# A change to a kernel

A Trainium2 kernel in raw Bass. Each change is traced through the code before it is run; then its result is given, and at the end why.

## The inputs

From the reference program:

~~~python
kernel_name = 'mk_audio_tower_d1_tok_aud1d512_r4_2ed2b3'
~~~

The reference program's inputs, by name, type and shape:

~~~text
x: float32 [64, 5000]
L0_tok_weight: float32 [16, 5000, 128]
L0_tok_bias: float32 [16, 128]
L0_tok_mask: float32 [5000, 128]
L0_attn_W_dq: float32 [128, 64]
L0_attn_W_uq: float32 [64, 128]
L0_attn_W_qr: float32 [64, 16]
L0_attn_W_dkv: float32 [128, 85]
L0_attn_W_ukv: float32 [85, 256]
L0_attn_W_kr: float32 [128, 16]
L0_attn_W_o: float32 [128, 128]
L0_attn_q_ln_g: float32 [64]
L0_attn_q_ln_b: float32 [64]
L0_attn_kv_ln_g: float32 [85]
L0_attn_kv_ln_b: float32 [85]
L0_ffn_gate_w: float32 [64, 128]
L0_ffn_w1: float32 [64, 128, 64]
L0_ffn_w3: float32 [64, 128, 64]
L0_ffn_w2: float32 [64, 64, 128]
L0_ffn_sw1: float32 [128, 128]
L0_ffn_sw3: float32 [128, 128]
L0_ffn_sw2: float32 [128, 128]
~~~

## The kernel

This version passes the check below. Parts that the changes do not touch are left out, as marked.

~~~python
import math
from contextlib import ExitStack
from itertools import islice
import numpy as np
import concourse.bass as bass
from concourse import mybir
ALU = mybir.AluOpType
ACT = mybir.ActivationFunctionType
AX = mybir.AxisListType
F32 = mybir.dt.float32
BF16 = mybir.dt.bfloat16
U32 = mybir.dt.uint32
I32 = mybir.dt.int32
P = 128
B, S, G, D = 64, 16, 5000, 128
NCH = 2 * B * (S // 2) // P
GC = G // P
GREM = G - GC * P
UC = GC // 3
UNITS = 6
RING = 2 * UNITS
NH, DH, R = 8, 16, 2
DK = DH + R
QP, KVP, RD = D // 2, 2 * D // 3, D // 8
E, H = 64, 64
SLOTS, SLOTS2 = 64, 32
NCH1 = 5
DIRECT = NCH - 2
ROWS = (E * SLOTS, E * SLOTS2)
PAIRS = E // 2
PG = 4
GROUPS1, GROUPS = ROWS[0] // (PG * P), sum(ROWS) // (PG * P)
# ... lines 33 to 36 left out
LEAD = 3
STORED_FIRST = 4
SCATTERED = {4: (0,), 5: (1,), 6: (2, 3), 7: (4,)}
HELD = 4
POOL_SHARE = (3, 3)
VECTOR_SHARE = (2, 1, 2, 1)
# ... lines 43 to 50 stand in the diff
def EXPERTS(g):
    slots = SLOTS if g < GROUPS1 else SLOTS2
    count = PG * P // slots
    return (g if g < GROUPS1 else g - GROUPS1) * count, count, slots
def X_BANK(i):
    return (0, 3, 4, 6, 0)[i]
# ... lines 57 to 66 left out
def A_BANK(j):
    return {NCH - 2: 0, NCH - 1: 5}.get(j, 6)
# ... lines 69 to 75 left out
def PLACE(g, n):
    slots = EXPERTS(g)[2]
    row, tile = n * slots % P, n * slots // P
    return row, tile, row // H, row % H
def EXPERT(g, n):
    first, _, slots = EXPERTS(g)
    return first + n if slots == SLOTS else first + n // 4 * 4 + n % 2 * 2 + n % 4 // 2
def natural(v):
    return v.rearrange("p (q y x) -> p q x y", y=2, x=2)
def as_round_two(v):
    return v.rearrange("p (q x y) -> p q x y", x=2, y=2)
def shape_constants():
    c = np.zeros((P, C_W), np.float32)
    c[:, C_ID:C_ID + P] = np.eye(P)
# ... lines 90 to 95 stand in the diff
    m = np.zeros((P, M_W + M_SLOTS), np.float32)
    m[:, M_W:] = np.arange(M_SLOTS)
    m[:, M_BEFORE:M_BEFORE + P] = batch[:, None] < batch[None, :]
    m[:, M_UPTO:M_UPTO + P] = batch[:, None] <= batch[None, :]
    m[:, M_SAME:M_SAME + P] = batch[:, None] * 2 + half[:, None] < batch[None, :] * 2 + half[None, :]
    return m
def tower_kernel(nc, x, tok_w, tok_b, tok_mask, W_dq, W_uq, W_qr, W_dkv, W_ukv, W_kr, W_o,
                 q_ln_g, q_ln_b, kv_ln_g, kv_ln_b, gate_w, w1, w3, w2, sw1, sw3, sw2, consts, masks, out):
    with ExitStack() as ctx:
        def sb(name, shape, dt=F32):
            return ctx.enter_context(nc.sbuf_tensor(name, shape, dt))
        def sem(name):
            return ctx.enter_context(nc.semaphore(name))
        xs_dram, ys_dram = ([nc.dram_tensor(f"expert_{name}_{r + 1}", (ROWS[r], D), F32, kind="Internal").ap()
                             for r in range(2)] for name in ("inputs", "outputs"))
        bank = [ctx.enter_context(nc.psum_tensor(f"bank{i}", [P, 512], F32)) for i in range(8)]
# ... lines 112 to 117 left out
        cst = sb("cst", [P, C_W])
        ltri = sb("ltri", [P, P], BF16)
        ones = sb("ones", [P, P], BF16)
        wproj = sb("wproj", [P, QP + KVP])
# ... lines 122 to 124 left out
        woT = sb("woT", [P, D])
# ... lines 126 to 131 left out
        shift = sb("shift", [P, 2])
        offset = sb("offset", [P, 2])
        hres = sb("hres", [P, NCH, D])
        xf = sb("xf", [P, NCH, D])
        xfT = sb("xfT", [P, NCH * P])
        xnT = sb("xnT", [P, P])
# ... lines 138 to 143 stand in the diff
        cqT = sb("cqT", [P, P])
        ckvT = sb("ckvT", [P, P])
        kcat = sb("kcat", [P, S, NH, DK])
        vcat = sb("vcat", [P, D, S])
        qcat = sb("qcat", [P, NH, DK])
        prod = sb("prod", [P, S * NH * DK])
        sc = sb("sc", [P, S * NH])
        mx = sb("mx", [P, 3, NH])
        o = sb("o", [P, D])
        top = sb("top", [P, NCH, 8])
        topi = sb("topi", [P, NCH, 8], U32)
        ew = sb("ew", [P, 3, NCH, 2])
        wts = sb("wts", [P, NCH, 2])
        msel = sb("msel", [P, NCH, E], BF16)
# ... lines 158 to 167 stand in the diff
        xs = ring_view(0, sum(ROWS) * D // P).rearrange("p (i d) -> p i d", d=D)
        ys = ring_view(6144, sum(ROWS) * D // P).rearrange("p (i d) -> p i d", d=D)
        yg = ring_view(12288, 2 * NCH * D).rearrange("p (i d) -> p i d", d=D)
        xsT = [ring_view(14336 + 512 * i, 512) for i in range(2)]
        hT = [ring_view(15360 + 256 * i, 256) for i in range(2)]
        sil = [ring_view(16384 + 256 * i, 256).rearrange("p (i h) -> p i h", h=H) for i in range(2)]
# ... lines 174 to 182 left out
        wo, gw, mrem = hres[:, NCH - 1, :], hres[:, NCH - 2, :], hres[:, NCH - 3, :]
        xn = qkn[:, 0:D]
        rjunk = prod[:, M_SLOTS:M_SLOTS + 2 * E].rearrange("p (k e) -> p k e", k=2)
        m_in = ring_view(0, M_W)
        m_bf = ring_view(512, M_W // 2).bitcast(BF16)
        sel_bf = ring_view(1024, NCH * E // 2).bitcast(BF16).rearrange("p (j e) -> p j e", e=E)
        pick = ring_view(1536, E)
        gates = ring_view(2048, NCH * E).rearrange("p (j e) -> p j e", e=E)
        f_sil = ring_view(3072, 2 * H).rearrange("p (a h) -> p a h", h=H)
# ... lines 192 to 199 stand in the diff
            return bank[A_BANK(j)][:, P:P + D]
        more = [bank[1][:, 0:2 * D], bank[1][:, 2 * D:4 * D], bank[4][:]]
        query = bank[3][:, C_QKV:C_QKV + D].rearrange("p (h d) -> p h d", d=DH)
        query_rope = bank[3][:, C_QKV + D:C_QKV + D + RD].rearrange("p (r h) -> p h r", r=R)
        ident = cst[:, C_ID:C_ID + P]
        iota = cst[:, C_IOTA:C_IOTA + E]
        s_x, s_cst, s_rem, s_mrem = sem("x_in"), sem("cst_in"), sem("rem_in"), sem("mrem_in")
        s_pw, s_qw, s_tw, s_sw = sem("proj_w_in"), sem("qkv_w_in"), sem("turned_w_in"), sem("shared_w_in")
# ... lines 208 to 213 left out
        s_xTp, s_xTs, s_wTp, s_wT, s_rope = (sem("x_transposed"), sem("xT_copied"), sem("w_transposed"),
                                             sem("wT_copied"), sem("rope_turned"))
        s_masked, s_pmask, s_remm, s_tok = sem("piece_masked"), sem("unit_masked_pool"), sem("rem_masked"), sem("third_summed")
        s_held = sem("mask_held")
        s_hres = sem("h_kept")
# ... lines 219 to 224 stand in the diff
        s_prod, s_v = sem("keys_times_query"), sem("values")
        s_sc, s_p, s_o, s_oT, s_oTs, s_att = (sem("scores"), sem("probs"), sem("heads"), sem("o_transposed"),
                                              sem("oT_copied"), sem("attended"))
        s_xf, s_xfT, s_xfTs, s_gate = sem("xf"), sem("xf_transposed"), sem("xfT_copied"), sem("gate_logits")
        s_sel, s_rank, s_slot, s_scat = (sem("selected"), sem("ranked"), sem("slots"),
                                                  [sem("scattered_1"), sem("scattered_2")])
        s_top, s_exp, s_gidx = sem("top2"), sem("top2_exp"), sem("gather_slots")
# ... lines 232 to 256 left out
        def _(sp):
            for j in range(NCH):
                for q in range(UNITS):
# ... lines 260 to 273 left out
                    if j == 1 and q == UNITS - 1:
                        sp.dma_start(wproj[:, 0:QP], W_dq).then_inc(s_pw, 16)
                        sp.dma_start(wproj[:, QP:QP + KVP], W_dkv).then_inc(s_pw, 16)
                        sp.dma_start(rope_in[:, 0, :], W_kr).then_inc(s_pw, 16)
                        sp.dma_start(rope_in[0:QP, 1, :], W_qr).then_inc(s_pw, 16)
                        sp.dma_start(wuq[0:QP, :], W_uq).then_inc(s_qw, 16)
                        sp.dma_start(wukv[0:KVP, :], W_ukv).then_inc(s_qw, 16)
                        for i, (v, n) in enumerate(((q_ln_g, QP), (q_ln_b, QP), (kv_ln_g, KVP), (kv_ln_b, KVP))):
# ... lines 282 to 306 left out
            sp.wait_ge(s_scat[0], 16 * 2 * NCH1)
# ... lines 308 to 317 left out
            sp.wait_ge(s_scat[1], 16 * 2 * (NCH - 1 - NCH1))
# ... lines 319 to 339 left out
        def _(pool):
# ... lines 341 to 343 left out
            pool.affine_select(out=ltri[:], in_=ones[:], pattern=[[1, P]], compare_op=ALU.is_ge, fill=0.0,
                               base=-1, channel_multiplier=-1).then_inc(s_ltri, 1)
            pool.wait_ge(s_pool, 1)
            def root(s_var, n, a, b, s_rstd):
                pool.wait_ge(s_var, n)
                pool.tensor_tensor(rstd[:, a:b], mv[:, a:b, 1], half[:, 0:b - a], ALU.pow).then_inc(s_rstd, 1)
            pieces = iter([(j, q) for j in range(NCH) for q in range(UNITS)])
            def mask_pieces(n):
                for j, q in islice(pieces, n):
# ... lines 353 to 356 left out
                    pool.tensor_tensor(unit(j, q, SPLIT(q // 2), UC), unit(j, q, SPLIT(q // 2), UC), mask[:, (m + SPLIT(q // 2)) * D:(m + UC) * D],
                                       ALU.mult).then_inc(s_pmask, 1)
            def root_h(j):
                root(s_var_h, j + 1, 0, 1, s_rstd_h)
            def root_qk(j):
                root(s_var_qk, j + 1, 1, 3, s_rstd_qk)
            def root_h2(j):
                root(s_var_h2, j + 1, 3, 4, s_rstd_h2)
            def scatter(j):
                if j == 0:
                    pool.wait_ge(s_zero[0], 32)
                if j == NCH1:
                    pool.wait_ge(s_zero[1], 16)
                pool.wait_ge(s_slot, j + 1)
                for k in range(2):
                    pool.indirect_dma_start(
                        out=xs_dram[j // NCH1], out_offset=bass.IndirectOffsetOnAxis(ap=s_idx[:, j, k:k + 1], axis=0),
                        in_=xf[:, j, :], in_offset=None, bounds_check=ROWS[j // NCH1] - 1, oob_is_err=False).then_inc(s_scat[j // NCH1], 16)
# ... lines 375 to 386 left out
            def mid(g):
# ... lines 388 to 390 left out
                pool.tensor_tensor(hm[g % 2], sil[g % 2], gt[g % 2], ALU.mult).then_inc(s_hm, 1)
# ... lines 392 to 405 left out
            mid(5)
            mid(6)
            mid(7)
            def gather(j):
                r = j // NCH1
# ... lines 411 to 425 stand in the diff
        @block.scalar
        def _(act):
            act.dma_start(cst[:], consts).then_inc(s_cst, 16)
            def hold_mask(t):
                act.wait_ge(s_mask[t], 16)
                act.copy(bank[MASK_BANK(t)][:], mask[:, t * UC * D:(t * UC + HELD) * D]).then_inc(s_held, 1)
            hold_mask(0)
            hold_mask(1)
            for i in range(5):
                act.wait_ge(s_xTp, i + 1)
                w = min(8, GC - 8 * i) * B
                act.copy(xT[:, 512 * i:512 * i + w], bank[X_BANK(i)][:, 0:w]).then_inc(s_xTs, 1)
            act.wait_ge(s_onesx, 1)
            act.copy(xrem[0:GREM, :], bank[X_BANK(4)][0:GREM, 448:512]).then_inc(s_xTs, 1)
            hold_mask(2)
            act.wait_ge(s_xTs, 6)
            for t in range(3):
                last = act.copy(more[t], mask[:, (t * UC + HELD) * D:(t * UC + SPLIT(t)) * D])
            last.then_inc(s_held, 1)
            def keep_h(j):
                act.wait_ge(s_tok, 3 * j + 3)
                act.copy(hres[:, j, :], bank[0][:, 0:D]).then_inc(s_hres, 1)
            offsets = [0]
            def norm(out, v, i):
                act.mul(offset[:, i:i + 1], shift[:, i:i + 1], rstd[:, 3 * i:3 * i + 1]).then_inc(s_off, 1)
                offsets[0] += 1
                act.wait_ge(s_off, offsets[0])
                return act.activation(out, v, ACT.Identity, bias=offset[:, i:i + 1], scale=rstd[:, 3 * i:3 * i + 1])
            def norm_h(j):
                act.wait_ge(s_rstd_h, j + 1)
                if j >= 1:
                    act.wait_ge(s_qkT, j)
# ... lines 458 to 464 stand in the diff
            def copy_qkv(j):
                turned_qk(j)
                heads_k(j)
                heads_v(j)
            def turned_qk(j):
                act.wait_ge(s_qkT, j + 1)
                act.activation(cqT[0:QP, :], bank[3][0:QP, 0:P], ACT.Identity, bias=lnp[0:QP, 1:2], scale=lnp[0:QP, 0:1])
                act.activation(ckvT[0:KVP, :], bank[3][0:KVP, P:2 * P], ACT.Identity,
                               bias=lnp[0:KVP, 3:4], scale=lnp[0:KVP, 2:3]).then_inc(s_qkTs, 1)
            def heads_k(j):
                act.wait_ge(s_qkv, j + 1)
                act.copy(kcat[:, 2 * j:2 * j + 2, :, DH:DK].rearrange("p a h r -> p a r h"),
                         bank[3][:, C_QKV + D + RD:C_QKV + D + 3 * RD].rearrange("p (a r h) -> p a r h", a=2, r=R))
                if j >= DIRECT:
                    act.copy(qcat[:, :, 0:DH], query)
                    act.copy(qcat[:, :, DH:DK], query_rope)
                act.copy(kcat[:, 2 * j:2 * j + 2, :, 0:DH],
                         bank[3][:, 0:2 * D].rearrange("p (a h d) -> p a h d", a=2, d=DH)).then_inc(s_kv, 1)
            def heads_v(j):
                act.wait_ge(s_v, j + 1)
                act.copy(vcat[:, :, 2 * j:2 * j + 2].rearrange("p f a -> p a f"),
                         bank[3][:, 0:2 * D].rearrange("p (a f) -> p a f", a=2)).then_inc(s_kv, 1)
            def probs(j):
                n = 2 * j + 2
                act.wait_ge(s_sc, j + 1)
                act.activation(raw(j), sc[:, 0:n * NH], ACT.Exp, scale=SCALE).then_inc(s_p, 1)
            def copy_oT(j):
                act.wait_ge(s_oT, j + 1)
                act.copy(oT[:], bank[A_BANK(j)][:, 0:P]).then_inc(s_oTs, 1)
            def copy_xfT(j):
                act.wait_ge(s_xfT, j + 1)
                act.copy(xfT[:, P * j:P * j + P], bank[A_BANK(j)][:, 256:384]).then_inc(s_xfTs, 1)
            for c in range(NCH):
# ... lines 498 to 500 left out
                if c == 2:
                    act.wait_ge(s_wTp, 1)
                    act.copy(woT[:], bank[6][:, 0:D]).then_inc(s_wT, 1)
                    act.copy(gwT[:], bank[6][:, D:D + E])
                    act.copy(as_round_two(gwT2[:]), natural(bank[6][:, D:D + E])).then_inc(s_wT, 1)
# ... lines 506 to 509 left out
                    for i in range(2):
                        act.dma_start(xs_dram[0].rearrange("(p r) d -> p (r d)", p=P)[:, 2048 * i:2048 * (i + 1)],
                                      zeros).then_inc(s_zero[0], 16)
                if c == 5:
                    act.dma_start(xs_dram[1].rearrange("(p r) d -> p (r d)", p=P), zeros).then_inc(s_zero[1], 16)
                if d >= 0:
# ... lines 516 to 523 stand in the diff
                if c == NCH - 1:
                    norm_h(a)
                    copy_xnT(a)
                if b >= 0:
                    probs(b)
                if 0 <= a < NCH - 2:
                    norm_h(a)
            def copy_xsT(g):
# ... lines 532 to 534 left out
                act.copy(xsT[g % 2], bank[T_BANK(g)][:]).then_inc(s_xsT, 1)
            def silu(g):
# ... lines 537 to 540 left out
                if g < GROUPS1:
                    act.copy(gt[g % 2], both[:, :, H:2 * H])
                act.activation(sil[g % 2], both[:, :, 0:H], ACT.Silu).then_inc(s_sil, 1)
            def copy_midT(g):
# ... lines 545 to 547 left out
                act.copy(hT[g % 2], bank[M_BANK(g)][:, 0:PG * H]).then_inc(s_hT, 1)
            def copy_y(g):
                act.wait_ge(s_m2, g + 1)
                act.copy(ys[:, PG * g:PG * g + PG, :], bank[Y_BANK(g)][:].rearrange("p (i d) -> p i d", d=D)).then_inc(s_ys, 1)
            def silu_shared(i):
                act.wait_ge(s_sh1, i + 1)
                if i == 1:
                    act.wait_ge(s_shs, 1)
                act.activation(ssil, bank[S_BANK(i)[0]][:], ACT.Silu).then_inc(s_ssil, 1)
            def score_exp(first, last):
                act.wait_ge(s_top, last)
# ... lines 559 to 574 stand in the diff
            silu(1)
            copy_xsT(2)
            copy_xfT(j)
            heads_k(l)
            heads_v(l)
            copy_midT(0)
# ... lines 581 to 628 left out
            score_exp(NCH1, NCH)
            act.wait_ge(s_flag, 1)
            full = act.value_load(flag_i[0:1, 0:1], min_val=0, max_val=1)
            with act.If(full == 1):
                with act.Fori(0, PAIRS) as i:
                    for j in range(NCH):
# ... lines 635 to 638 left out
                        act.copy(f_midT, bank[1][:, 0:P]).then_inc(s_fT, 1)
        @block.tensor
        def _(pe):
            pe.wait_ge(s_cst, 16)
            pe.wait_ge(s_x, 16)
            for c in range(GC):
                if c == 32:
                    pe.wait_ge(s_xTs, 1)
                last = pe.transpose(bank[X_BANK(c // 8)][:, (c % 8) * B:(c % 8 + 1) * B], xst[:, c:GC * P:GC], ident[0:B, 0:B])
                if c % 8 == 7:
                    last.then_inc(s_xTp, 1)
            pe.transpose(bank[X_BANK(4)][0:GREM, 448:512], xst[:, GC * P:G], ident[0:B, 0:B]).then_inc(s_xTp, 1)
            pe.wait_ge(s_xTs, 6)
            def sum_genes(j, n):
# ... lines 653 to 661 left out
                for c in range(a, b):
                    for par in range(2):
                        last = pe.matmul(bank[0][64 * par:64 * par + 64, 0:D], xT[:, (UC * t + c) * B:(UC * t + c + 1) * B],
                                         unit(j, 2 * t + par, c, c + 1), start=(t == 0 and c == 0), stop=False)
                if n == 11:
# ... lines 667 to 669 left out
                    for par in range(2):
                        last = pe.matmul(bank[0][64 * par:64 * par + 64, 0:D], xrem[0:GREM + 1, :],
                                         wrem[:, 2 * j + par, :], start=False, stop=True)
                if n % 4 == 3:
                    last.then_inc(s_tok, 1)
            def turn_xn(j):
# ... lines 676 to 680 left out
                pe.transpose(bank[3][:, 0:P], xn, ident).then_inc(s_xnT, 1)
            def project(j):
                pe.wait_ge(s_xnTs, j + 1)
                pe.matmul(bank[3][:, C_QKV:C_QKV + QP + KVP], xnT[:], wproj[:], start=True, stop=True).then_inc(s_proj, 1)
            def turn_qk(j):
                pe.wait_ge(s_qkn, j + 1)
                pe.transpose(bank[3][0:QP, 0:P], qkn[:, 0:QP], ident)
                pe.transpose(bank[3][0:KVP, P:2 * P], qkn[:, QP:], ident).then_inc(s_qkT, 1)
            def qkv(j):
                pe.wait_ge(s_qkTs, j + 1)
                for hf in range(2):
                    pe.matmul(bank[3][64 * hf:64 * hf + 64, C_QKV + D:C_QKV + D + RD], cqT[0:QP, 64 * hf:64 * hf + 64],
                              wqr[0:QP, 2 * j + hf].rearrange("p r h -> p (r h)"), start=True, stop=True)
                pe.matmul(bank[3][:, C_QKV:C_QKV + D], cqT[0:QP, :], wuq[0:QP, :], start=True, stop=True)
                for par in range(2):
                    for hf in range(2):
                        pe.matmul(bank[3][64 * hf:64 * hf + 64, C_QKV + D + RD + RD * par:C_QKV + D + 2 * RD + RD * par],
                                  xnT[:, 64 * par:64 * par + 64], wkr[:, 2 * j + par].rearrange("p r h -> p (r h)"),
                                  start=True, stop=True)
                for par in range(2):
                    for hf in range(2):
                        last = pe.matmul(bank[3][64 * hf:64 * hf + 64, D * par:D * par + D],
                                         ckvT[0:KVP, 64 * par:64 * par + 64], wukv[0:KVP, 0:D], start=True, stop=True)
                last.then_inc(s_qkv, 1)
            def values(j):
                pe.wait_ge(s_kv, 2 * j + 1)
                for par in range(2):
                    for hf in range(2):
                        last = pe.matmul(bank[3][64 * hf:64 * hf + 64, D * par:D * par + D],
                                         ckvT[0:KVP, 64 * par:64 * par + 64], wukv[0:KVP, D:2 * D], start=True, stop=True)
                last.then_inc(s_v, 1)
            def turn_o(j):
                pe.wait_ge(s_o, j + 1)
# ... lines 714 to 722 stand in the diff
            def gate(j):
                pe.wait_ge(s_xfTs, j + 1)
                pe.matmul(bank[A_BANK(j)][:, 384:384 + E], xfT[:, P * j:P * j + P], (gwT if j < NCH1 else gwT2)[:], start=True, stop=True).then_inc(s_gate, 1)
            def rank_tokens(j):
                pe.wait_ge(s_sel, j + 1)
                pe.wait_ge(s_top, j + 1)
                first = 0 if j < NCH1 else NCH1
                last = pe.matmul(bank[A_BANK(j)][:, 448:448 + E], ltri[:], msel[:, j], start=True, stop=(j == first))
                for i in range(first, j):
                    last = pe.matmul(bank[A_BANK(j)][:, 448:448 + E], ones[:], msel[:, i], start=False, stop=(i == j - 1))
                last.then_inc(s_rank, 1)
            for c in range(NCH):
                b, d = c - 2, c - 3
                if c == 2:
                    pe.wait_ge(s_tw, 32)
                    pe.transpose(bank[6][:, 0:D], wo, ident)
                    pe.transpose(bank[6][:, D:D + E], gw[0:E, :], ident[0:E, 0:E]).then_inc(s_wTp, 1)
                    pe.wait_ge(s_wT, 2)
# ... lines 741 to 747 stand in the diff
                if project_b:
                    turn_xn(b)
                if attend_d:
                    attend(d)
                if project_b:
# ... lines 753 to 775 left out
            def turn_xs(g):
# ... lines 777 to 780 left out
                if g < GROUPS1:
                    for i in range(PG):
                        last = pe.transpose(bank[T_BANK(g)][:, i * P:(i + 1) * P], xs[:, PG * g + i, :], ident)
                    last.then_inc(s_t1, 1)
                else:
                    for i in range(PG):
                        pe.matmul(bank[T_BANK(g)][:, i * P:(i + 1) * P], xs[:, PG * g + i, :], ident, start=i == 0, stop=False)
            def add_last(g):
                n = slice(PG * P * (g - GROUPS1), PG * P * (g - GROUPS1 + 1))
                pe.wait_ge(s_hot, g - GROUPS1 + 1)
                pe.matmul(bank[T_BANK(g)][:], xf[:, NCH - 1, :], hot[:, n], start=False, stop=True).then_inc(s_t1, 1)
            def up(g):
                count, slots = EXPERTS(g)[1:]
# ... lines 794 to 796 left out
                if g == GROUPS1 + 1:
                    pe.wait_ge(s_slot, NCH)
                if g >= 2:
                    pe.wait_ge(s_hm, g if g <= GROUPS1 else g - 1)
                for n in range(count):
                    row, tile = PLACE(g, n)[:2]
                    last = pe.matmul(bank[U_BANK(g)][row:row + slots, tile * P:(tile + 1) * P],
                                     xsT[g % 2][:, n * slots:(n + 1) * slots],
                                     w13[:, EXPERT(g, n)].rearrange("p a h -> p (a h)"), start=True, stop=True)
                last.then_inc(s_m1, 1)
            def turn_mid(g):
# ... lines 808 to 812 left out
                for i in range(PG):
                    for par in range(2):
                        rows = slice(H * par, H * par + H)
                        last = pe.matmul(bank[M_BANK(g)][rows, i * H:(i + 1) * H], hm[g % 2][rows, i, :], ident[rows, rows],
                                         start=True, stop=True)
                last.then_inc(s_t2, 1)
            def down(g):
                count, slots = EXPERTS(g)[1:]
# ... lines 821 to 827 left out
                for n in range(count):
                    row, tile, par, col = PLACE(g, n)
                    last = pe.matmul(bank[Y_BANK(g)][row:row + slots, tile * D:(tile + 1) * D],
                                     hT[g % 2][H * par:H * par + H, tile * H + col:tile * H + col + slots],
                                     w2p[H * par:H * par + H, EXPERT(g, n) // 2, :], start=True, stop=True)
                last.then_inc(s_m2, 1)
            def shared_up(i):
# ... lines 835 to 837 left out
                for a in range(2):
                    last = pe.matmul(bank[S_BANK(i)[a]][:], sw13[:, a, :], xfT[:, 512 * i:512 * i + 512], start=True, stop=True)
                last.then_inc(s_sh1, 1)
            def shared_down(i):
                pe.wait_ge(s_shs, i + 1)
                pe.wait_ge(s_ys, GROUPS - 1)
                for c in range(4):
                    last = pe.matmul(bank[S_BANK(i)[2]][:, c * D:(c + 1) * D], shs[:, c * P:(c + 1) * P], sw2s, start=True, stop=True)
                last.then_inc(s_sh2, 1)
# ... lines 847 to 900 left out
            for r, js in enumerate((range(NCH1), range(NCH1, NCH))):
                for j in js:
                    last = pe.matmul(bank[6][:, E * r:E * r + E], ones[:], msel[:, j], start=(j == js[0]), stop=(j == js[-1]))
            last.then_inc(s_total, 1)
# ... lines 905 to 925 left out
            with pe.If(full == 1):
                pe.wait_ge(s_fsel, NCH)
                pe.wait_ge(s_ys, GROUPS)
                for j in range(NCH):
                    if j >= 1:
                        pe.wait_ge(s_fgate, j)
                    for i in range(NCH):
                        m = M_UPTO if i < j else M_SAME if i == j else M_BEFORE
                        last = pe.matmul(bank[6][:, 0:E], m_bf[:, m:m + P], sel_bf[:, i, :], start=(i == 0), stop=(i == NCH - 1))
                    last.then_inc(s_fpos, 1)
                with pe.Fori(0, PAIRS) as i:
                    for j in range(NCH):
                        pe.wait_ge(s_facc, i * NCH + (j + 1))
                        pe.matmul(bank[0][:, 0:4 * H], xfT[:, P * j:P * j + P],
                                  w13[:].rearrange("p e a h -> p (e a h)")[:, bass.ds(i * (4 * H), 4 * H)],
                                  start=True, stop=True).then_inc(s_f1, 1)
                        pe.wait_ge(s_fmid, i * NCH + (j + 1))
                        pe.transpose(bank[1][:, 0:P], f_mid, ident).then_inc(s_ft, 1)
                        pe.wait_ge(s_fT, i * NCH + (j + 1))
                        pe.matmul(bank[2][:, 0:D], f_midT, w2p[:].rearrange("p i d -> p (i d)")[:, bass.ds(i * D, D)],
                                  start=True, stop=True).then_inc(s_f2, 1)
        @block.vector
        def _(dve):
            chain = [0]
            def mark(ins):
                chain[0] += 1
                ins.then_inc(s_dve, 1)
            def marked():
                dve.wait_ge(s_dve, chain[0])
            def then(ins):
                mark(ins)
                marked()
            dve.memset(ones[:], 1.0).then_inc(s_ones, 1)
            dve.memset(xrem[0:GREM + 1, :], 1.0).then_inc(s_onesx, 1)
            def turn_rope():
                dve.wait_ge(s_cst, 16)
                dve.wait_ge(s_pw, 64)
                for n, w, wr in ((P, wkr, 0), (QP, wqr, 1)):
                    win = rope_in[0:n, wr, :].rearrange("p (a h r) -> p a r h", a=1, r=R)
                    x1, x2 = (win[:, :, r, :].to_broadcast([n, S, NH]) for r in range(R))
                    cos, sin = (cst[0:n, c:c + S].rearrange("p (s a) -> p s a", a=1).to_broadcast([n, S, NH])
                                for c in (C_COS, C_SIN))
# ... lines 968 to 971 left out
                    mark(dve.tensor_tensor(w[0:n, :, 0, :], x1, cos, ALU.mult))
                    mark(dve.tensor_tensor(tmp, x2, sin, ALU.mult))
                    mark(dve.tensor_tensor(w[0:n, :, 1, :], x2, cos, ALU.mult))
                    mark(dve.tensor_tensor(tmp2, x1, sin, ALU.mult))
                    marked()
                    dve.tensor_tensor(w[0:n, :, 0, :], w[0:n, :, 0, :], tmp, ALU.subtract)
                    dve.tensor_tensor(w[0:n, :, 1, :], w[0:n, :, 1, :], tmp2, ALU.add).then_inc(s_rope, 1)
            pieces = iter([(j, t, held) for j in range(NCH) for t in range(3) for held in (1, 0)])
            def mask_pieces(n):
                for j, t, held in islice(pieces, n):
# ... lines 982 to 989 left out
                    elif j == 0:
                        m = mask[:, (t * UC + a) * D:(t * UC + b) * D]
                    else:
                        dve.wait_ge(s_held, 4)
                        m = more[t]
# ... lines 995 to 1009 stand in the diff
                n, f = 2 * j + 2, NH * DK
                dve.wait_ge(s_kv, 2 * j + 2 if j < DIRECT else 2 * j + 1)
                keys, pr = kcat[:, 0:n], prod[:, 0:n * f].rearrange("p (s h d) -> p s h d", h=NH, d=DK)
                if j < DIRECT:
                    main, turned = query, query_rope
                else:
                    main, turned = qcat[:, :, 0:DH], qcat[:, :, DH:DK]
                mark(dve.tensor_tensor(pr[:, :, :, 0:DH], keys[:, :, :, 0:DH], over_keys(main, n), ALU.mult))
                dve.tensor_tensor(pr[:, :, :, DH:DK], keys[:, :, :, DH:DK], over_keys(turned, n), ALU.mult).then_inc(s_prod, 1)
                dve.wait_ge(s_prod, j + 1)
                marked()
                if j == NCH - 1:
                    dve.wait_ge(s_sil, 2)
                then(dve.tensor_reduce(raw(j).rearrange("p (h s) -> p s h", h=NH),
                                       prod[:, 0:n * f].rearrange("p (s h d) -> p s h d", h=NH, d=DK), AX.X, ALU.add))
                then(dve.memset(raw(j)[0:64].rearrange("p (h s) -> p h s", h=NH)[:, :, n - 1:n], NEG))
            def less_max(j):
                n = 2 * j + 2
                sv = raw(j).rearrange("p (h s) -> p h s", h=NH)
                then(dve.tensor_reduce(mx[:, 0, :], sv, AX.X, ALU.max))
                dve.tensor_tensor(sc[:, 0:n * NH].rearrange("p (h s) -> p h s", h=NH), sv,
                                  mx[:, 0, :].rearrange("p (h a) -> p h a", a=1).to_broadcast([P, NH, n]),
                                  ALU.subtract).then_inc(s_sc, 1)
            def weigh_values(j):
# ... lines 1034 to 1036 left out
                mark(dve.tensor_reduce(mx[:, 1, :], raw(j).rearrange("p (h s) -> p h s", h=NH), AX.X, ALU.add))
                then(dve.tensor_tensor(prod[:, 0:n * D].rearrange("p (h d s) -> p h d s", d=DH, s=n),
                                       vcat[:, :, 0:n].rearrange("p (h d) s -> p h d s", d=DH),
                                       raw(j).rearrange("p (h a s) -> p h a s", h=NH, a=1).to_broadcast([P, NH, DH, n]),
                                       ALU.mult))
                mark(dve.reciprocal(mx[:, 2, :], mx[:, 1, :]))
            def sum_heads(j):
                n = 2 * j + 2
                then(dve.tensor_reduce(o_raw(j), prod[:, 0:n * D].rearrange("p (f s) -> p f s", f=D), AX.X, ALU.add))
                dve.tensor_tensor(o[:].rearrange("p (h d) -> p h d", d=DH), o_raw(j).rearrange("p (h d) -> p h d", d=DH),
                                  mx[:, 2, :].rearrange("p (h a) -> p h a", a=1).to_broadcast([P, NH, DH]), ALU.mult).then_inc(s_o, 1)
            def heads(j):
                weigh_values(j)
                sum_heads(j)
# ... lines 1051 to 1072 stand in the diff
                then(dve.max(top[:, j, :], logits))
                dve.tensor_scalar(msel[:, j], logits, top[:, j, 1:2], None, ALU.is_ge).then_inc(s_sel, 1)
                dve.max_index(topi[:, j, :], top[:, j, :], logits).then_inc(s_top, 1)
            def place(j):
                dve.wait_ge(s_rank, j + 1)
                dve.wait_ge(s_top, j + 1)
                for k in range(2):
                    mark(dve.scalar_tensor_tensor(rjunk[:, k], iota, topi[:, j, k:k + 1], bank[A_BANK(j)][:, 448:448 + E],
# ... lines 1081 to 1092 stand in the diff
                    dve.wait_ge(s_iota, 16)
                    dve.wait_ge(s_slot, NCH)
# ... lines 1095 to 1112 stand in the diff
                    dve.wait_ge(s_mrem, 16)
# ... lines 1114 to 1121 stand in the diff
                if a >= 0:
                    stats_h(a)
                if d >= 0:
                    place(d)
                if b >= 0:
                    scores(b)
# ... lines 1128 to 1131 left out
            def shared_mid(i):
# ... lines 1133 to 1135 left out
                dve.tensor_tensor(shs, ssil, bank[S_BANK(i)[1]][:], ALU.mult).then_inc(s_shs, 1)
            def add_shared(i):
                dve.wait_ge(s_sh2, i + 1)
                hv = hres[:, 4 * i:4 * i + 4, :].rearrange("p j d -> p (j d)")
                dve.tensor_tensor(hv, hv, bank[S_BANK(i)[2]][:], ALU.add).then_inc(s_shared, 1)
            def mid(g):
                dve.wait_ge(s_sil, g + 1)
                dve.wait_ge(s_t2, g - 1)
                dve.tensor_tensor(hm[g % 2], sil[g % 2], bank[U_BANK(g)][:].rearrange("p (i f) -> p i f", f=2 * H)[:, :, H:2 * H],
                                  ALU.mult).then_inc(s_hm, 1)
            def weights(first, last):
                n = slice(first, last)
                dve.wait_ge(s_exp, 1 if first == 0 else 2)
                then(dve.tensor_scalar(ew[:, 1, n], ew[:, 0, n], 1.0, None, ALU.add))
                then(dve.reciprocal(ew[:, 2, n], ew[:, 1, n]))
                then(dve.scalar_tensor_tensor(ew[:, 0, n, 0], ew[:, 2, n, 0], 1e-20, ew[:, 2, n, 1], ALU.add, ALU.add))
                then(dve.reciprocal(ew[:, 0, n, 1], ew[:, 0, n, 0]))
                for i in range(2):
                    mark(dve.scalar_tensor_tensor(wts[:, n, i], ew[:, 2, n, i], ROUTE_SCALE, ew[:, 0, n, 1], ALU.mult, ALU.mult))
                marked()
            def combine(j):
                dve.wait_ge(s_yg[j], 32)
                dve.wait_ge(s_shared, j // 4 + 1)
                then(dve.scalar_tensor_tensor(fin[:, j, :], yg[:, 2 * j, :], wts[:, j, 0:1], hres[:, j, :], ALU.mult, ALU.add))
# ... lines 1160 to 1190 stand in the diff
            dve.wait_ge(s_total, 1)
            for r in range(2):
                mark(dve.tensor_reduce(flag[:, r:r + 1], bank[6][:, E * r:E * r + E], AX.X, ALU.max))
            marked()
            then(dve.scalar_tensor_tensor(flag[:, 0:1], flag[:, 1:2], float(SLOTS // SLOTS2), flag[:, 0:1], ALU.mult, ALU.max))
            dve.tensor_scalar(flag_i[:], flag[:, 0:1], float(SLOTS), None, ALU.is_gt).then_inc(s_flag, 1)
# ... lines 1197 to 1204 left out
            weights(NCH1, NCH)
# ... lines 1206 to 1208 left out
            with dve.If(full == 1):
                dve.wait_ge(s_fm, 16)
                mark(dve.tensor_copy(m_bf, m_in))
                for j in range(NCH):
                    then(dve.tensor_scalar(pick, iota, topi[:, j, 0:1], None, ALU.is_equal))
                    if j < NCH1:
                        dve.scalar_tensor_tensor(sel_bf[:, j, :], iota, topi[:, j, 1:2], pick, ALU.is_equal, ALU.add).then_inc(s_fsel, 1)
                    else:
                        then(dve.scalar_tensor_tensor(pick_n, iota, topi[:, j, 1:2], pick, ALU.is_equal, ALU.add))
                        dve.tensor_copy(natural(sel_bf[:, j, :]), as_round_two(pick_n)).then_inc(s_fsel, 1)
                    dve.wait_ge(s_fsel, j + 1)
                for j in range(NCH):
                    if j >= 1:
                        dve.wait_ge(s_fgate, j)
                    then(dve.scalar_tensor_tensor(pick, iota, topi[:, j, 0:1], wts[:, j, 0:1].to_broadcast([P, E]),
                                                  ALU.is_equal, ALU.mult))
                    mark(dve.scalar_tensor_tensor(gates[:, j, :], iota, topi[:, j, 1:2], wts[:, j, 1:2].to_broadcast([P, E]),
                                                  ALU.is_equal, ALU.mult))
                    marked()
                    if j < NCH1:
                        then(dve.tensor_tensor(pick_n, pick, gates[:, j, :], ALU.add))
                    else:
                        then(dve.tensor_tensor(natural(pick_n), as_round_two(pick), as_round_two(gates[:, j, :]), ALU.add))
                    dve.wait_ge(s_fpos, j + 1)
                    dve.scalar_tensor_tensor(gates[:, j, :], bank[6][:, 0:E], float(CAP), pick_n, ALU.is_lt, ALU.mult).then_inc(s_fgate, 1)
                dve.wait_ge(s_out, 16 * NCH)
                dve.wait_ge(s_fgate, NCH)
                dve.tensor_copy(fin[:], hres[:]).then_inc(s_facc, 1)
                with dve.Fori(0, PAIRS) as i:
                    for j in range(NCH):
                        dve.wait_ge(s_fsil, i * NCH + (j + 1))
                        dve.tensor_tensor(f_mid.rearrange("p (a h) -> p a h", h=H), f_sil,
                                          bank[0][:, 0:4 * H].rearrange("p (a f) -> p a f", a=2)[:, :, H:2 * H],
                                          ALU.mult).then_inc(s_fg, 1)
                        dve.wait_ge(s_fg, i * NCH + (j + 1))
                        gj = gates[:, j, bass.ds(i * 2, 2)].rearrange("p (a b) -> p a b", b=1)
                        dve.tensor_tensor(f_mid.rearrange("p (a h) -> p a h", h=H), f_mid.rearrange("p (a h) -> p a h", h=H),
                                          gj.to_broadcast([P, 2, H]), ALU.mult).then_inc(s_fmid, 1)
                        dve.wait_ge(s_f2, i * NCH + (j + 1))
                        dve.tensor_tensor(fin[:, j, :], fin[:, j, :], bank[2][:, 0:D], ALU.add).then_inc(s_facc, 1)
# ... lines 1249 to 1252 left out
def kernel(**inputs):
# ... lines 1254 to 1266 left out
    for i, (shape, dtype) in enumerate(_OUTS):
# ... lines 1268 to 1273 left out
~~~

## The check

Each version is built for the chip and then run in the instruction-level simulator with its race detector on. The run must end, and the outputs must be finite and agree with the reference within bounds. A version can fail by a data race, a semaphore race, a deadlock, NaN or inf, wrong values, a read of memory that it has not written, or a refusal by the build. The simulator fills memory that was never written with NaN and refuses most reads of bytes that still belong to an earlier tile.

## Change 1, to the kernel above

~~~diff
--- before.py
+++ after.py
@@ -43,8 +43,7 @@
 EPS = 1e-5
 NEG = -3.0e38
 SCALE = 1.0 / math.sqrt(DK)
-FAR = 100000.0
-C_ID, C_IOTA, C_COS, C_SIN, C_W = 0, 128, 192, 208, 224
+C_ID, C_IOTA, C_COS, C_SIN, C_EPS, C_W = 0, 128, 192, 208, 224, 226
 C_QKV = 2 * P
 M_BEFORE, M_UPTO, M_SAME, M_W = 0, P, 2 * P, 3 * P
 M_SLOTS = E * SLOTS2
@@ -90,6 +89,8 @@
     c[:, C_IOTA:C_IOTA + E] = np.arange(E)
     c[:, C_COS:C_COS + S] = np.cos(np.arange(S))
     c[:, C_SIN:C_SIN + S] = np.sin(np.arange(S))
+    c[:, C_EPS] = math.sqrt(EPS / QP)
+    c[:, C_EPS + 1] = math.sqrt(EPS / KVP)
     return c
 def order_masks():
     half, batch = np.arange(P) // B, np.arange(P) % B
@@ -138,6 +139,7 @@
         oT = sb("oT", [P, P])
         stats = sb("stats", [P, 4, 6])
         warm = sb("warm", [P, 1])
+        sq_junk = sb("square_junk", [P, 2, KVP])
         mv = sb("mv", [P, 4, 2])
         rstd = sb("rstd", [P, 4])
         qkn = sb("qkn", [P, QP + KVP])
@@ -158,10 +160,8 @@
         flag = sb("flag", [P, 2])
         flag_i = sb("flag_i", [P, 1], I32)
         rank = sb("rank", [P, 2])
-        slot = sb("slot", [P, NCH, 2])
         last_slot = sb("last_slot", [P, 2])
-        s_idx = sb("scatter_index", [P, NCH, 2], U32)
-        g_idx = sb("gather_index", [P, NCH, 2], U32)
+        s_idx = sb("slot_index", [P, NCH, 2], U32)
         wrem = w2p[0:GREM + 1, 0:S, :]
         def ring_view(a, n):
             return ring[:, a:a + n]
@@ -192,8 +192,6 @@
         f_mid = ring_view(3328, 2 * H)
         f_midT = ring_view(3584, P)
         pick_n = ring_view(3840, E)
-        def far(j):
-            return bank[A_BANK(j)][:, 2 * P:2 * P + 2]
         def raw(j):
             return bank[A_BANK(j)][:, 0:(2 * j + 2) * NH]
         def o_raw(j):
@@ -219,6 +217,8 @@
         s_var_h, s_var_qk, s_var_h2 = sem("variance_h"), sem("variance_qk"), sem("variance_h2")
         s_rstd_h, s_rstd_qk, s_rstd_h2 = sem("rstd_h"), sem("rstd_qk"), sem("rstd_h2")
         s_off = sem("norm_offset")
+        s_centred = sem("projections_centred")
+        s_res = sem("residual_kept")
         s_xn, s_xnT, s_xnTs, s_proj = sem("xn"), sem("xn_transposed"), sem("xnT_copied"), sem("projected")
         s_qkn, s_qkT, s_qkTs, s_qkv, s_kv = (sem("qk_normed"), sem("qk_transposed"), sem("qkT_copied"), sem("qkv"),
                                              sem("qkv_copied"))
@@ -411,15 +411,16 @@
                 for k in range(2):
                     pool.indirect_dma_start(
                         out=yg[:, 2 * j + k, :], out_offset=None, in_=ys_dram[r],
-                        in_offset=bass.IndirectOffsetOnAxis(ap=g_idx[:, j, k:k + 1], axis=0),
+                        in_offset=bass.IndirectOffsetOnAxis(ap=s_idx[:, j, k:k + 1], axis=0),
                         bounds_check=ROWS[r] - 1, oob_is_err=False).then_inc(s_yg[j], 16)
-            pool.wait_ge(s_gidx, 2)
+            pool.wait_ge(s_slot, NCH - 1)
             pool.wait_ge(s_yout[0], 16 * GROUPS1)
             for j in range(GATHERED_EARLY):
                 gather(j)
             pool.wait_ge(s_ys, GROUPS)
             for j in range(GATHERED_EARLY, NCH1):
                 gather(j)
+            pool.wait_ge(s_gidx, 1)
             pool.wait_ge(s_yout[1], 16 * (GROUPS - GROUPS1))
             for j in range(NCH1, NCH):
                 gather(j)
@@ -458,7 +459,20 @@
                 norm(xn, hres[:, j, :], 0).then_inc(s_xn, 1)
             def norm_xf(j):
                 act.wait_ge(s_rstd_h2, j + 1)
-                norm(xf[:, j, :], hres[:, j, :], 1).then_inc(s_xf, 1)
+                norm(xf[:, j, :], bank[A_BANK(j)][:, P:P + D], 1).then_inc(s_xf, 1)
+                act.copy(hres[:, j, :], bank[A_BANK(j)][:, P:P + D]).then_inc(s_res, 1)
+            def square_qk(j):
+                act.wait_ge(s_proj, j + 1)
+                if j >= 1:
+                    act.wait_ge(s_qkn, j)
+                for i, (a, n) in enumerate(((C_QKV, QP), (C_QKV + QP, KVP))):
+                    last = act.activation(sq_junk[:, i, 0:n], bank[3][:, a:a + n], ACT.Square, bias=cst[:, C_EPS + i:C_EPS + i + 1],
+                                          scale=1.0 / math.sqrt(n), accum_out=mv[:, 1 + i, 1:2])
+                last.then_inc(s_var_qk, 1)
+            def norm_qk(j):
+                act.wait_ge(s_rstd_qk, j + 1)
+                act.activation(qkn[:, 0:QP], bank[3][:, C_QKV:C_QKV + QP], ACT.Identity, scale=rstd[:, 1:2])
+                act.activation(qkn[:, QP:], bank[3][:, C_QKV + QP:C_QKV + QP + KVP], ACT.Identity, scale=rstd[:, 2:3]).then_inc(s_qkn, 1)
             def copy_xnT(j):
                 act.wait_ge(s_xnT, j + 1)
                 act.copy(xnT[:], bank[3][:, 0:P]).then_inc(s_xnTs, 1)
@@ -516,8 +530,12 @@
                     copy_oT(d)
                 if b >= 0:
                     copy_xnT(b)
+                    square_qk(b)
                 if d >= 0:
                     norm_xf(d)
+                if b >= 0:
+                    norm_qk(b)
+                if d >= 0:
                     copy_xfT(d)
                 if b >= 0:
                     copy_qkv(b)
@@ -559,16 +577,20 @@
                 act.activation(ew[:, 0, first:last], top[:, first:last, 0:2], ACT.Exp, scale=-1.0).then_inc(s_exp, 1)
             j, k, l = NCH - 3, NCH - 2, NCH - 1
             keep_h(l)
+            square_qk(k)
             score_exp(0, NCH1)
+            norm_qk(k)
+            norm_h(l)
             turned_qk(k)
-            norm_h(l)
             heads_k(k)
             copy_oT(j)
             heads_v(k)
+            copy_xnT(l)
             copy_xsT(0)
-            copy_xnT(l)
+            square_qk(l)
             copy_xsT(1)
             probs(k)
+            norm_qk(l)
             silu(0)
             turned_qk(l)
             norm_xf(j)
@@ -714,9 +736,10 @@
                 if 1 <= j < NCH - 2:
                     pe.wait_ge(s_slot, j)
                 pe.transpose(bank[A_BANK(j)][:, 0:P], o[:], ident).then_inc(s_oT, 1)
+                pe.matmul(bank[A_BANK(j)][:, P:P + D], ident, hres[:, j, :], start=True, stop=False)
             def attend(j):
                 pe.wait_ge(s_oTs, j + 1)
-                pe.matmul(bank[A_BANK(j)][:, P:P + D], oT[:], woT[:], start=True, stop=True).then_inc(s_att, 1)
+                pe.matmul(bank[A_BANK(j)][:, P:P + D], oT[:], woT[:], start=False, stop=True).then_inc(s_att, 1)
             def turn_xf(j):
                 pe.wait_ge(s_xf, j + 1)
                 pe.transpose(bank[A_BANK(j)][:, 256:384], xf[:, j, :], ident).then_inc(s_xfT, 1)
@@ -741,7 +764,7 @@
                     pe.wait_ge(s_ltri, 1)
                     pe.wait_ge(s_rope, 2)
                     pe.wait_ge(s_qw, 16 * 6)
-                    pe.wait_ge(s_pw, 16 * 4)
+                    pe.wait_ge(s_centred, 2)
                 project_b, attend_d = b >= 0, d >= 0
                 if attend_d:
                     turn_o(d)
@@ -995,15 +1018,10 @@
                     dve.tensor_tensor(both(j, t, a, b), both(j, t, a, b),
                                       m.rearrange("p (u f) -> p u f", u=1).to_broadcast([P, 2, (b - a) * D]),
                                       ALU.mult).then_inc(s_masked, 1)
-            def aggregate(a, b, s_var):
-                for i in range(a, b):
-                    mark(dve.bn_aggr(mv[:, i, :], stats[:, i, :]))
-                marked()
-                if i in (0, 3):
-                    dve.tensor_scalar(shift[:, i // 3:i // 3 + 1], mv[:, i, 0:1], -1.0, None, ALU.mult)
-                dve.tensor_scalar(mv[:, a:b, 1], mv[:, a:b, 1], EPS, None, ALU.add).then_inc(s_var, 1)
-            def norm(out, v, i):
-                return dve.tensor_scalar(out, v, mv[:, i, 0:1], rstd[:, i:i + 1], ALU.subtract, ALU.mult)
+            def aggregate(i, s_var):
+                then(dve.bn_aggr(mv[:, i, :], stats[:, i, :]))
+                dve.tensor_scalar(shift[:, i // 3:i // 3 + 1], mv[:, i, 0:1], -1.0, None, ALU.mult)
+                dve.tensor_scalar(mv[:, i, 1:2], mv[:, i, 1:2], EPS, None, ALU.add).then_inc(s_var, 1)
             def over_keys(q, n):
                 return q.rearrange("p (a h) d -> p a h d", a=1).to_broadcast([P, n, NH, q.shape[2]])
             def scores(j):
@@ -1051,22 +1069,21 @@
             def stats_h(j):
                 dve.wait_ge(s_hres, j + 1)
                 then(dve.bn_stats(stats[:, 0, :], hres[:, j, :]))
-                aggregate(0, 1, s_var_h)
-            def stats_qk(j):
-                dve.wait_ge(s_proj, j + 1)
-                mark(dve.bn_stats(stats[:, 1, :], bank[3][:, C_QKV:C_QKV + QP]))
-                mark(dve.bn_stats(stats[:, 2, :], bank[3][:, C_QKV + QP:C_QKV + QP + KVP]))
+                aggregate(0, s_var_h)
+            def centre_projections():
+                dve.wait_ge(s_pw, 64)
+                for i, (a, n) in enumerate(((0, QP), (QP, KVP))):
+                    mark(dve.tensor_reduce(mx[:, i, 0:1], wproj[:, a:a + n], AX.X, ALU.add))
                 marked()
-                aggregate(1, 3, s_var_qk)
-            def norm_qk(j):
-                dve.wait_ge(s_rstd_qk, j + 1)
-                norm(qkn[:, 0:QP], bank[3][:, C_QKV:C_QKV + QP], 1)
-                norm(qkn[:, QP:], bank[3][:, C_QKV + QP:C_QKV + QP + KVP], 2).then_inc(s_qkn, 1)
-            def add_attended(j):
+                for i, n in enumerate((QP, KVP)):
+                    mark(dve.tensor_scalar(mx[:, i, 1:2], mx[:, i, 0:1], 1.0 / n, None, ALU.mult))
+                marked()
+                for i, (a, n) in enumerate(((0, QP), (QP, KVP))):
+                    dve.tensor_scalar(wproj[:, a:a + n], wproj[:, a:a + n], mx[:, i, 1:2], None, ALU.subtract).then_inc(s_centred, 1)
+            def stats_h2(j):
                 dve.wait_ge(s_att, j + 1)
-                then(dve.tensor_tensor(hres[:, j, :], hres[:, j, :], bank[A_BANK(j)][:, P:P + D], ALU.add))
-                then(dve.bn_stats(stats[:, 3, :], hres[:, j, :]))
-                aggregate(3, 4, s_var_h2)
+                then(dve.bn_stats(stats[:, 3, :], bank[A_BANK(j)][:, P:P + D]))
+                aggregate(3, s_var_h2)
             def choose(j):
                 dve.wait_ge(s_gate, j + 1)
                 logits = bank[A_BANK(j)][:, 384:384 + E]
@@ -1081,12 +1098,8 @@
                                                   ALU.is_equal, ALU.mult, accum_out=rank[:, k:k + 1]))
                 marked()
                 slots = float(SLOTS if j < NCH1 else SLOTS2)
-                for k in range(2):
-                    mark(dve.tensor_scalar(slot[:, j, k:k + 1], topi[:, j, k:k + 1], slots, rank[:, k:k + 1], ALU.mult, ALU.add))
-                mark(dve.tensor_scalar(far(j), rank[:], slots, FAR, ALU.is_ge, ALU.mult))
-                marked()
                 where = s_idx[:, j, :] if j < NCH - 1 else last_slot[:]
-                dve.tensor_tensor(where, slot[:, j, :], far(j), ALU.add).then_inc(s_slot, 1)
+                dve.scalar_tensor_tensor(where, topi[:, j, 0:2], slots, rank[:], ALU.mult, ALU.add).then_inc(s_slot, 1)
             def mark_slots(g):
                 n = slice(PG * P * (g - GROUPS1), PG * P * (g - GROUPS1 + 1))
                 if g == GROUPS1:
@@ -1095,18 +1108,15 @@
                 then(dve.tensor_scalar(hot[:, n], slot_iota[:, n], last_slot[:, 0:1], None, ALU.is_equal))
                 dve.scalar_tensor_tensor(hot[:, n], slot_iota[:, n], last_slot[:, 1:2], hot[:, n],
                                          ALU.is_equal, ALU.add).then_inc(s_hot, 1)
-            def gather_slots(r, first, last):
-                dve.tensor_scalar(g_idx[:, first:last], slot[:, first:last], float(ROWS[r] - 1), None, ALU.min).then_inc(s_gidx, 1)
             mask_pieces(LEAD)
             for c in range(NCH):
                 a, b, d = c - 1, c - 2, c - 3
                 mask_pieces(VECTOR_SHARE[0])
                 if d >= 0:
-                    add_attended(d)
-                if b >= 0:
-                    stats_qk(b)
+                    stats_h2(d)
                 if c == 1:
                     turn_rope()
+                    centre_projections()
                 mask_pieces(VECTOR_SHARE[1])
                 if c == 0:
                     dve.wait_ge(s_rem, 32)
@@ -1114,8 +1124,6 @@
                     dve.tensor_tensor(wrem[0:GREM], wrem[0:GREM],
                                       mrem[0:GREM, :].rearrange("p (a n) -> p a n", a=1).to_broadcast([GREM, S, D]),
                                       ALU.mult).then_inc(s_remm, 1)
-                if b >= 0:
-                    norm_qk(b)
                 mask_pieces(VECTOR_SHARE[2])
                 if d >= 0:
                     choose(d)
@@ -1160,31 +1168,26 @@
                 dve.scalar_tensor_tensor(fin[:, j, :], yg[:, 2 * j + 1, :], wts[:, j, 1:2], fin[:, j, :],
                                          ALU.mult, ALU.add).then_inc(s_fin, 1)
             j, k, l = NCH - 3, NCH - 2, NCH - 1
-            stats_qk(k)
             stats_h(l)
-            norm_qk(k)
             heads(j)
             scores(k)
             less_max(k)
-            stats_qk(l)
-            add_attended(j)
-            norm_qk(l)
+            stats_h2(j)
             heads(k)
             scores(l)
             less_max(l)
             choose(j)
-            add_attended(k)
+            stats_h2(k)
             heads(l)
             place(j)
             choose(k)
-            add_attended(l)
+            stats_h2(l)
             place(k)
-            gather_slots(0, 0, NCH1)
             weights(0, NCH1)
             choose(l)
             place(l)
             mark_slots(GROUPS1)
-            gather_slots(1, NCH1, NCH)
+            dve.tensor_copy(s_idx[:, l, :], last_slot[:]).then_inc(s_gidx, 1)
             mark_slots(GROUPS1 + 1)
             for g in range(GROUPS1 + 2, GROUPS):
                 mark_slots(g)
~~~

### Trace

1. The hunks, in order.
 - Constants: `FAR` goes; `C_EPS = 224`, `C_W = 226`; `shape_constants` fills columns 224 and 225.
 - Buffers: `sq_junk` [P,2,85] is added; `slot`, `g_idx` and `far(j)` go; `s_idx` now serves scatter and gather.
 - Semaphores: `s_centred` and `s_res` are added.
 - Pool: gathers read `s_idx`, waiting on `s_slot` NCH-1, then `s_gidx` 1.
 - Scalar: `norm_xf` reads the A bank and copies it to `hres`; `square_qk` and `norm_qk` are new; loop and tail are reordered.
 - Tensor: `turn_o` adds an identity matmul of `hres`; `attend` uses `start=False`; the `s_pw` wait becomes `s_centred` 2.
 - Vector: `stats_qk`, `norm_qk`, `add_attended`, `far` and `gather_slots` go; `centre_projections`, `stats_h2` and an `s_idx[:, l]` copy come.

2. Sizes. NCH = 2·64·8/128 = 8, QP = 64, KVP = 85, NCH1 = 5. `sq_junk` adds 680 bytes per partition and `cst` 8; `slot` and `g_idx` release 128. Net growth is about 560 bytes. The full total cannot be formed from the printed lines.

3. Centring. LayerNorm subtracts the mean of xn·W over output columns. Subtracting each row's mean from W makes that mean zero. `wproj[:, 0:64]` and `[:, 64:149]` are reduced along X into `mx[:, i, 0:1]`, scaled by 1/n, then subtracted. The waits: `s_pw` 64, `marked()` after the sums, `marked()` after the scaling. `mx` is first used by attention at c=2 on the same queue, after `scores`. Its first write `mx[:, 0, :]` in `less_max` comes behind many waited instructions. Does another reader of `wproj` run before centring? `project` alone reads it, behind `s_centred` 2. The four `s_pw` DMAs include `rope_in`, all counted by 64.

4. Square. activation computes func(scale·in + bias), so the sum over n of (x/√n + √(EPS/n))² = mean(x²) + 2√EPS·mean(x)+ EPS. With mean x = 0 this is var + EPS. The bias operand is `cst[:, 224+i]`, an fp32 [P,1] written by the constants DMA. The scalar engine issued that DMA itself; does anything on it wait for `s_cst`? `act.wait_ge(s_xTp, 1)` follows PE's `wait_ge(s_cst, 16)`, so it is ordered. `accum_out=mv[:, 1+i, 1:2]`: is the accumulator reset per instruction? Two activations each carry their own output; the Trainium skill describes it as the sum along the free dim. The last one increments `s_var_qk`; the first accumulator is earlier on the same strict FIFO. Pool `root_qk` waits `s_var_qk` j+1 and raises `mv[:, 1:3, 1]` to the power `half` into `rstd[:, 1:3]`. Completion of the second implies the first on an in-order engine.

5. Overwrites of `mv[:,1:3]` and `sq_junk`. `square_qk(j)` waits `s_qkn` j, which follows `norm_qk(j-1)` and thus `s_rstd_qk` j, so pool has read `mv`. `rstd[:, 1:3]` for j is written after `s_var_qk` j+1, after `s_qkn` j: the old reads are done. `qkn` is written by `norm_qk(j)`: PE's read by `turn_qk(j-1)` signals `s_qkT` j. Does `norm_qk(j)` wait on this? `xn = qkn[:, 0:D]`, and `norm_h(j)` waits `s_qkT` j on the same queue before. Does `norm_qk(j)` come after PE has read xn by transpose? `s_proj` j+1 follows `s_xnTs`, `s_xnT`. The `xn` write by `norm_h(j)` and the later `qkn` write lie on one queue with the `s_xnT` chain between.

6. Order on scalar in the loop. `norm_h(a)` for a = b+1 sits at the end of trip c, after `copy_qkv(b)`, whose `turned_qk(b)` waited `s_qkT` b+1. In trip c: `keep_h`, `copy_oT(d)`, `copy_xnT(b)`, `square_qk(b)`, `norm_xf(d)`, `norm_qk(b)`, `copy_xfT(d)`, `copy_qkv(b)`. PE: `turn_o(d)`, `turn_xn(b)`, `attend(d)`, `project(b)`. `norm_xf(d)` needs `s_rstd_h2` from pool `root_h2(d)`, which waits for vector `stats_h2(d)`, and that needs `s_att`. No cycle. `place(d)` on vector later needs `rank_tokens`, as before.
 Tail: `keep_h(7)`, `square_qk(6)`, `score_exp(0,5)`, `norm_qk(6)`, `norm_h(7)`, `turned_qk(6)`. `norm_h(7)` waits `s_qkT` 7, from PE `turn_qk(6)`, which needs `s_qkn` 7 from `norm_qk(6)`. It holds. `score_exp(0, 5)` waits `s_top` 5, i.e. `choose(4)`, made at c=7. `norm_h(7)` overwrites `xn` columns 0:128 after `turn_qk(6)` read them, and `s_qkT` covers both transposes. At c=7 `norm_h(6)` and `copy_xnT(6)` run before. `norm_h(7)` also needs `s_rstd_h` 8, from pool `root_h(7)`, which waits for vector `stats_h(7)`, and that waits only `s_hres` 8 from `keep_h(7)`.

7. Bank 3 during the tail. `copy_xnT(7)` writes `xnT`; PE `qkv(6)` still reads it. It now follows `heads_v(6)`, which waited `s_v` 7, after `qkv(6)`. `square_qk(7)` waits `s_proj` 8, and `project(7)` writes `C_QKV` columns. Does vector still read `query` of j=6? DIRECT = 6, so 6 and 7 use `qcat`. `heads_k(7)` overwrites `qcat` after `scores(6)`: `probs(6)` waits `s_sc` 7, ahead of `heads_k(7)`. PE's order in this tail is left out.

8. `s_qkn` used by both. `project(j)` for j ≤ 5 overwrites `query` of j-1 being read by vector: PE's guard in `turn_xn` is left out. `turn_qk(j)` overwrites bank 3 columns 0:149 while scalar `norm_qk` reads 256 and up; it waits `s_qkn` j+1. `qkv(j)` overwrites 256.. after `s_qkTs`. Formerly vector's reads in `stats_qk(b)` ordered bank 3; now scalar's reads do, with PE waiting on later signals. Bank 3 conflict between scalar and vector: could `square_qk(b)` run while vector `scores(b-1)` reads bank 3? `project(b)` follows `turn_xn(b)`'s guards, needed already for PE against vector.

9. A bank accumulation. `turn_o(j)`: a transpose into columns 0:128 with `s_oT`, then `pe.matmul(bank[A_BANK(j)][:, P:P + D], ident, hres[:, j, :], start=True, stop=False)`. The increment is on the transpose, and the matmul after it writes the same bank while scalar `copy_oT(j)` waits `s_oT` j+1 and reads `bank[A_BANK(j)][:, 0:P]`. Is this a PSUM bank conflict? The matmul streams fp32 right behind the transpose; nothing orders scalar's read against it. The Trainium skill's PSUM page says a TensorE write and a ScalarE read of one bank and quadrant at once raise a collision even at disjoint columns. PE waits for `s_oTs` only in `attend`, after `turn_xn(b)`. So from j=0 the identity matmul on bank 6 and `act.copy(oT[:], bank[6][:, 0:P])` have no edge between them. Did the old code have such a pair? There the transpose was the only write before `s_oTs`; `attend` came behind it. So the hazard is new, and it recurs at every j.

10. Values there. ident.T @ hres = hres, start clears the bank's bits, the attend matmul adds with `start=False` on the same columns. `turn_xf` lies later. The sum is hres + attended. `hres[:, j]` is read by PE in `turn_o(j)`, its writer scalar `keep_h(j)`; `s_o` j+1 follows vector's `scores(j)`, ordered through `s_hres` and later chains.

11. `norm_xf(j)` and the bank. It reads the A bank twice, signalling `s_xf` on the first; `turn_xf(j)` waits only `s_xf` j+1 and then transposes into `bank[A_BANK(j)][:, 256:384]`. The following `act.copy(hres[:, j, :], bank[A_BANK(j)][:, P:P + D])` reads the same bank, signalling `s_res`. No printed PE line waits `s_res`. Again a TensorE write beside a ScalarE read in one bank, unordered. Bank 6 serves j=0..5.

12. Slots. `far` moves overflow out; without it a rank past capacity lands in the next expert's rows, yet the `full` path recomputes everything. For the last chunk j=7, `last_slot` is copied to `s_idx` and signals `s_gidx`. Finite data; bounds check keeps the rest. `s_idx` for 0..6 is written by `place`, with pool waiting `s_slot` 7.

13. Forecast. The two same-bank pairs of steps 9 and 11 come first, in the first chunk. The most exposed is the identity matmul issued straight behind the signalled transpose, with scalar's `copy_oT` released between them. Values, slots and centring hold on the printed lines. The expected outcome is a PSUM conflict reported by the race detector, unless it distinguishes only overlapping columns.

Verdict before the run: it fails with a data race (chance of passing: 32 in 100).

### Result

The version failed with a data race.

~~~text
PsumBankConflict: PSUM bank conflict (core 0): Activation READ(bank6) and the earlier PE WRITE(bank6) both use PSUM bank 6, partitions 0-31, and nothing orders them: the earlier instruction is PE instruction #303 and engine Activation is only synchronized with PE instructions through #302.
Prior Instruction I-1399 :  PE Matmult out=[dt.float32@bank6_set+128:[[512, 128], [1, 128]]] in=[dt.float32@hres_set:[[1024, 128], [1, 128]], dt.float32@cst_set:[[226, 128], [1, 128]]] start_tensor_calc=True stop_tensor_calc=False tile_size=(128, 128) tile_position=(0, 0) 
Current Instruction I-584 : ACT TensorCopy wait:S[o_transposed]>=1 out=[dt.float32@oT_set:[[128, 128], [1, 128]]] in=[dt.float32@bank6_set:[[512, 128], [1, 128]]]  update:S[oT_copied]++1
~~~

## Trying a fix

Step 9 names it: PE #303 is the identity matmul writing `bank6` from column 128, while `copy_oT` waits `o_transposed`, raised by #302, the transpose. Move that increment to the matmul. Step 11's unawaited `s_res` is the same slip; `turn_xf` must wait for it.

~~~diff
--- before.py
+++ after.py
@@ -736,6 +736,6 @@
                 if 1 <= j < NCH - 2:
                     pe.wait_ge(s_slot, j)
-                pe.transpose(bank[A_BANK(j)][:, 0:P], o[:], ident).then_inc(s_oT, 1)
-                pe.matmul(bank[A_BANK(j)][:, P:P + D], ident, hres[:, j, :], start=True, stop=False)
+                pe.transpose(bank[A_BANK(j)][:, 0:P], o[:], ident)
+                pe.matmul(bank[A_BANK(j)][:, P:P + D], ident, hres[:, j, :], start=True, stop=False).then_inc(s_oT, 1)
             def attend(j):
                 pe.wait_ge(s_oTs, j + 1)
@@ -743,4 +743,5 @@
             def turn_xf(j):
                 pe.wait_ge(s_xf, j + 1)
+                pe.wait_ge(s_res, j + 1)
                 pe.transpose(bank[A_BANK(j)][:, 256:384], xf[:, j, :], ident).then_inc(s_xfT, 1)
             def gate(j):
~~~

Matmuls complete in order, so `s_oT` on the second covers both writes before `copy_oT` reads. `s_res` rises once per `norm_xf(j)`, so `turn_xf` finds j + 1 and writes after the copy's read. Neither count changes, and the scalar queue needs nothing from PE between its two operations, so no cycle arises. The remaining risk is a fault hidden in the reordered tail, where PE's order is not printed. Chance of passing: 77 in 100.

The patched version passed the check.

The run confirms both edges together; the patched version was not run on a chip. The patch cures the fault and keeps the residual sum in PSUM. It gives up the overlap of `copy_oT` with the identity matmul and of `turn_xf` with the copy into `hres`, overlaps that one bank forbids. The `s_res` wait was never tested alone, so the run does not prove that the detector would have stopped there.

## Why change 1 failed

The deciding rule is in the Trainium skill's PSUM page: TensorE and ScalarE must be ordered on one bank and quadrant, even at disjoint columns. That page measured `PSUM_COLLISION` for a TensorE write beside a ScalarE read, mostly with wrong data read. A chip would meet this fault whenever the two accesses overlap in time; this version was not run on one.

Before the change, in the printed loop, `attend`, behind `s_oTs`, was the next PE write to that bank after `turn_o`'s transpose.

The trace in hindsight. The forecast was right, and step 9 decided it. One statement in step 8 is false: "`turn_qk(j)` overwrites bank 3 columns 0:149". The two transposes write `0:P` and `P:2 * P`, so columns 0:256; 64 + 85 = 149 is the width of `qkn`. `norm_qk` still reads from 256 up. The bound "for j ≤ 5" in the same step stops one short: `project(6)` also overwrites the `query` of j = 5, which `scores(5)` reads from bank 3, since `DIRECT` is 6.

The result settles step 13's doubt: the message names bank 6 and partitions 0-31, although columns 0:128 and 128:256 are disjoint. Step 11's pair, `turn_xf` beside the copy into `hres`, was never reported by a run; the patched version orders it through `s_res`. Steps 7 and 8 rested partly on left-out PE lines, and the passing run showed no fault there.

To carry over. When an instruction that reads or writes PSUM is added behind the one that carries the semaphore increment, check whether it uses a bank and quadrant that the released engine is about to read or write. Disjoint columns do not separate the two; the increment covers nothing issued after it.
